# A change to a kernel

A Trainium2 kernel in raw Bass. Each change is traced through the code before it is run; then its result is given, and at the end why.

## The inputs

From the reference program:

~~~python
kernel_name = 'mk_decoder_postln_d1_seqx_r8_f940e2'
~~~

The reference program's inputs, by name, type and shape:

~~~text
x: float32 [16, 128, 256]
fside_S2_0: float32 [128]
ctx_2048: float32 [16, 128, 256]
L0_attn_wq: float32 [256, 256]
L0_attn_wk: float32 [256, 256]
L0_attn_wv: float32 [256, 256]
L0_attn_wo: float32 [256, 256]
L0_attn_fq1_w: float32 [16, 16]
L0_attn_fq1_b: float32 [16]
L0_attn_fq2_w: float32 [16, 16]
L0_attn_fq2_b: float32 [16]
L0_attn_fk1_w: float32 [16, 16]
L0_attn_fk1_b: float32 [16]
L0_attn_fk2_w: float32 [16, 16]
L0_attn_fk2_b: float32 [16]
L0_attn_norm_w: float32 [16]
L0_xattn_k: float32 [16, 256]
L0_ffn_gate_W_packed: int32 [2048, 128]
L0_ffn_gate_scales: float32 [2048, 8]
L0_ffn_up_W_packed: int32 [2048, 128]
L0_ffn_up_scales: float32 [2048, 8]
L0_ffn_down_W_packed: int32 [256, 1024]
L0_ffn_down_scales: float32 [256, 64]
~~~

## The kernel

This version passes the check below. Parts that the changes do not touch are left out, as marked.

~~~python
import concourse.bass as bass
from concourse import mybir
from contextlib import ExitStack
F32 = mybir.dt.float32
F32R = mybir.dt.float32r
I32 = mybir.dt.int32
F16 = mybir.dt.float16
ALU = mybir.AluOpType
ACT = mybir.ActivationFunctionType
AX = mybir.AxisListType
P = 128
B, S, D = 16, 128, 256
H, DK = 16, 16
NB = 4
G = B // NB
T = NB * S
KT = D // P
HT = 8
CH, CI = 16, 8
F = 2048
NT = F // P
QC = 256
NQ = F // QC
NTOEP = 4
NU_S = KT * NB
LN_EPS = 1e-5
RMS_EPS = 1e-5
STEPS = 10
def count(eng, sem, per_group, g, k):
    value = per_group * g + k
    if isinstance(value, int) and value <= 0:
        return
    eng.wait_ge(sem, value)
def nothing(*_):
    pass
def decoder_layer(nc, x, xT, ctx, ctxT, wq, wk, wvT, woT, fT, bias, skip, toep,
# ... lines 37 to 42 left out
    with ExitStack() as stack:
        def sb(name, shape, dt=F32):
            return stack.enter_context(nc.sbuf_tensor(name, shape, dt))
        def sem(name):
            return stack.enter_context(nc.semaphore(name))
# ... lines 48 to 50 left out
        wo_sb = sb("wo_sb", [P, KT, D])
        ffn_hi = sb("ffn_hi", [P, 3, 2, F], F32R)
        ffn_lo = sb("ffn_lo", [P, 3, 2, F], F32R)
        toep_sb = sb("toep_sb", [P, NTOEP, 2 * P])
        ident = sb("ident", [P, P])
# ... lines 56 to 64 left out
        with ExitStack() as early:
            def sbe(name, shape, dt=F32):
                return early.enter_context(nc.sbuf_tensor(name, shape, dt))
# ... lines 68 to 98 left out
        front_ps = stack.enter_context(nc.psum_tensor("front_bank", [P, 4, T], F32))
        psum = [None] * 4 + [stack.enter_context(nc.psum_tensor(f"bank{i}", [P, T], F32)) for i in range(4, 8)]
        fb = [front_ps[:, i, :] for i in range(4)]
        def o_part(mt):
            return front_ps[:, :, 256 + mt * S:256 + (mt + 1) * S]
        def factor_part(mt):
            return front_ps[:, :, mt * S:(mt + 1) * S]
        def by_seq(tile, mt):
            return tile[:, mt, :].rearrange("p (b t) -> p b t", t=S)
        gate_ps, up_ps = psum[4], psum[5]
        down_ps = psum[6:8]
        skip_ps = x2T_ps = psum[4:6]
        def sems(*names):
            return [sem(n) for n in names]
        ld_fold, ld_wo, ld_factors, ld_small, ld_xT, ld_x, ld_ctxT, ld_ctx, stored = sems(
            "ld_fold", "ld_wo", "ld_factors", "ld_small", "ld_xT", "ld_x", "ld_ctxT", "ld_ctx", "stored")
        ld_w = sems("ld_w_even", "ld_w_odd")
        ld_toep = sems(*[f"ld_toep{i}" for i in range(NTOEP)])
        fold_mm, proj_mm, v_mm, s_mm, o_mm, ms_mm, rT_mm, wo_mm, x1T_mm = sems(
            "fold_mm", "proj_mm", "v_mm", "s_mm", "o_mm", "ms_mm", "rT_mm", "wo_mm", "x1T_mm")
        y_mm, cT_mm, skip_mm, x2T_mm, gate_mm, up_mm, down_mm = sems(
            "y_mm", "cT_mm", "skip_mm", "x2T_mm", "gate_mm", "up_mm", "down_mm")
        foldhi_ready, foldlo_ready, wvhi_ready, wvlo_ready, xhi_ready, xlo_ready = sems(
            "foldhi_ready", "foldlo_ready", "wvhi_ready", "wvlo_ready", "xhi_ready", "xlo_ready")
        q2_ready, v_ready, sq_ready, wide_ready, rT_ready, x1T_ready = sems(
            "q2_ready", "v_ready", "sq_ready", "wide_ready", "rT_ready", "x1T_ready")
        x2hi_ready, gelu_ready, ihi_ready, whi_ready = sems(
            "x2hi_ready", "gelu_ready", "ihi_ready", "whi_ready")
        dve_const, bd_ready, qk_ready, sm_ready, on_ready, z_ready, conv_ready = sems(
            "dve_const", "bd_ready", "qk_ready", "sm_ready", "on_ready", "z_ready", "conv_ready")
        ms_ready, newton_step, rms_ready, half_ready, sk_ready, x2lo_ready, inter_ready, ilo_ready = sems(
            "ms_ready", "newton_step", "rms_ready", "half_ready", "sk_ready", "x2lo_ready", "inter_ready", "ilo_ready")
        shifted, masked, deq_ready, wlo_ready = sems("shifted", "masked", "deq_ready", "wlo_ready")
        y_ready, st_ready, mv_ready, ve_ready, ln_ready = (
            sems(*[f"{n}{i}" for i in (1, 2, 3)]) for n in ("y_ready", "st_ready", "mv_ready", "ve_ready", "ln_ready"))
        x1_ready, x2_ready, res_ready = ln_ready
        spread_ready = sems("spread_even_ready", "spread_odd_ready")
        filled, const_ready, pool_mask, kv_ready, prod_ready = sems(
            "filled", "const_ready", "pool_mask", "kv_ready", "prod_ready")
        last_mm, last_stored = sems("last_mm", "last_stored")
        rstd_ready = sems("rstd_ready1", "rstd_ready2", "rstd_ready3")
        raw_w = sb("raw_w", [P, 2, QC], I32)
        raw_s = sb("raw_s", [P, 2, QC])
        code = sb("code", [P, 2, QC], I32)
        code_f16 = code[:].bitcast(F16)[:, :, 1::2]
        weight = sb("weight", [P, 2, 2, QC])
        x2T_hi = sb("x2T_hi", [P, 2, T], F32R)
        x2T_lo = sb("x2T_lo", [P, 2, T], F32R)
        inter_hi = sb("inter_hi", [P, 2, T], F32R)
        raw_q = ctxT_sb
        raw_k = x1T_sb
        f_bd = gate_q[:].rearrange("p k (b s) -> p (k b) s", s=P)[:, 0:4, :]
        raw_wq = raw_q[:].rearrange("p k (a n) -> p (k a) n", n=D)[:, 0:KT, :]
        raw_wk = raw_k[:].rearrange("p k (a n) -> p (k a) n", n=D)[:, 0:KT, :]
        def channels(tile, kt, h):
            return tile[:, kt, :].rearrange("p (b c) -> p b c", c=S)[:, :, h * CI:(h + 1) * CI]
        def pairs(tile, i):
            return tile[:, i, :].rearrange("p (k b j i) -> p k b j i", k=KT, b=NB, i=CI)
        units = [(m, c) for c in range(NQ) for m in range(3)]
        NU = len(units)
        packed = [(gate_p, gate_s), (up_p, up_s), (down_p, down_s)]
        scores = [("score", u) for u in range(NU_S + 1)]
        conv = [("conv", h) for h in range(CH)]
        slots = [[] for _ in range(NT)]
        for n in range(4):
            slots[n] = scores[2 * n:2 * n + 2]
        pause = ("pause", 0)
        slots[4] = [scores[NU_S], ("squares", 0), ("squares", 1)]
        slots[5] = [("sums", 0), ("sums", 1), ("rms", 0)]
        slots[6] = [pause, pause, ("wide", 0)]
        slots[7] = [("factor", 0), pause, pause]
        slots[8] = [("outproj", 0), ("outproj", 1), pause]
        slots[9] = [("norm", 0), pause, ("x1T", 0)]
        slots[10] = [pause, pause, conv[0]]
        for n in range(5):
            slots[11 + n] = conv[3 * n + 1:3 * n + 4]
        def with_piece(name, k):
            return name in ("rms", "wide", "factor", "norm") or name == "score" and k < NU_S
        SECOND = [(0, 1, 0) if 3 <= s <= 9 else (0, 0, 0) for s in range(NT)]
        START = 1
        FIRST = START + 4 + sum(with_piece(*stage) for slot in slots for stage in slot)
        UNITS_FIRST = FIRST + 2
        def schedule(eng, turn, front, gate, up, down, unpack, finish):
            pieces = iter(range(NU + 2))
            def beside(times=1):
                for _ in range(times):
                    for n in pieces:
                        unpack(n)
                        break
            def run(g, stages):
                for name, k in stages:
                    if name in front:
                        front[name](g, k)
            def slot(prev, g, s, times=(0, 0, 0)):
                each = -(-len(slots[s]) // 3)
                for i, part in enumerate((gate, up, down)):
                    beside(times[i])
                    part(prev, s)
                    if g is not None:
                        run(g, slots[s][i * each:(i + 1) * each])
            beside(START)
            turn(None, None, 0, lambda pair: beside(1))
            for s in range(NT):
                for stage in slots[s]:
                    run(0, [stage])
                    if with_piece(*stage):
                        beside()
            turn(None, 0, 1, lambda pair: beside(pair // 2))
            for s in range(NT):
                slot(0, 1, s, SECOND[s])
            with eng.Fori(2, G) as g:
                turn(g - 2, g - 1, g)
                for s in range(NT):
                    slot(g - 1, g, s)
            turn(G - 2, G - 1, None)
            for s in range(NT):
                slot(G - 1, None, s)
            finish()
        def spread_waits(eng, g, u):
            mt, b = u // NB, u % NB
            count(eng, qk_ready, 4, g, 2 * mt + 1)
            if u >= 4:
                count(eng, s_mm, NU_S, g, u - 3)
            elif u < 2:
                count(eng, y_mm, 16, g, 0)
                count(eng, conv_ready, 16, g, 0)
            return mt, b
        block = stack.enter_context(nc.Block())
        @block.sync
        def _(sp):
            def load_xT(g, tok):
                count(sp, v_mm, 2, g, 0)
                sp.dma_start(xT_sb[:], xT_v[:, :, bass.ds(tok, T)]).then_inc(ld_xT, 16)
            def load(g):
                tok, seq = (g * T, g * NB) if isinstance(g, int) else (sp.snap(g * T), sp.snap(g * NB))
                if not isinstance(g, int) or g:
                    load_xT(g, tok)
                if isinstance(g, int):
                    sp.wait_ge(*((z_ready, 16 * g) if g else (fold_mm, 4)))
                else:
                    count(sp, stored, 16, g, -16)
                sp.dma_start(ctxT_sb[:], ctxT_v[:, :, bass.ds(tok, T)]).then_inc(ld_ctxT, 16)
                count(sp, x2_ready, NB, g, 0)
                sp.dma_start(x_sb[:], x_v[:, bass.ds(seq, NB), :]).then_inc(ld_x, 16)
                sp.dma_start(ctx_sb[:], ctx_v[:, bass.ds(seq, NB), :]).then_inc(ld_ctx, 16)
            sp.dma_start(raw_wq, wq.rearrange("(k p) n -> p k n", p=P)).then_inc(ld_fold, 16)
            sp.dma_start(raw_wk, wk.rearrange("(k p) n -> p k n", p=P)).then_inc(ld_fold, 16)
            load_xT(0, 0)
            def fetch(u):
                m, c = units[u]
                codes, scales = packed[m]
                sp.dma_start(raw_w[:, u % 2, :], codes[:, c * QC:(c + 1) * QC]).then_inc(ld_w[u % 2], 16)
                src = scales[:, c * QC:(c + 1) * QC].unsqueeze(1).broadcast_to([HT, P // HT, QC])
                sp.dma_start(raw_s[:, u % 2, :], src).then_inc(ld_w[u % 2], 16)
            fetch(0)
            fetch(1)
            load(0)
            for u in range(2, len(units)):
                if u == UNITS_FIRST:
                    load(1)
                sp.wait_ge(deq_ready, u - 1)
                fetch(u)
            with sp.Fori(2, G) as g:
                load(g)
            for j in range(2):
                sp.wait_ge(res_ready, NB * (G - 1) + 2 * j + 2)
                pair = slice(2 * j, 2 * j + 2)
                at = (G - 1) * NB + 2 * j
                sp.dma_start(out_v[:, at:at + 2, :], res_sb[:, pair]).then_inc(last_stored, 16)
            sp.wait_ge(stored, 16 * (G - 1))
            sp.wait_ge(last_stored, 32)
        @block.gpsimd
        def _(pool):
            nc.gpsimd.memset(ident[:], 0.0).then_inc(filled, 1)
            nc.gpsimd.memset(causal[:], 1.0).then_inc(filled, 1)
            nc.gpsimd.memset(head_one[:], 1.0).then_inc(filled, 1)
            nc.gpsimd.memset(skip_mat[:], 1.0).then_inc(filled, 1)
            nc.gpsimd.memset(minus_half[:], -0.5).then_inc(filled, 1)
            nc.gpsimd.memset(v_sb[:], 0.0).then_inc(filled, 1)
            pool.wait_ge(filled, 6)
            masks = ((head_one, HT, DK), (skip_mat, CH, CI))
            for tile, n, w in masks:
                nc.gpsimd.affine_select(out=tile[:], in_=tile[:], compare_op=ALU.is_ge, fill=0.0, base=0,
                                        pattern=[[-w, n], [0, w]], channel_multiplier=1).then_inc(pool_mask, 1)
            pool.wait_ge(pool_mask, 2)
            for tile, n, w in masks:
                nc.gpsimd.affine_select(out=tile[:], in_=tile[:], compare_op=ALU.is_ge, fill=0.0, base=w - 1,
                                        pattern=[[w, n], [0, w]], channel_multiplier=-1).then_inc(const_ready, 1)
            nc.gpsimd.affine_select(out=ident[:], in_=ident[:], compare_op=ALU.not_equal, fill=1.0,
                                    base=0, pattern=[[-1, P]], channel_multiplier=1).then_inc(const_ready, 1)
            nc.gpsimd.affine_select(out=causal[:], in_=causal[:], compare_op=ALU.is_ge, fill=0.0,
                                    base=0, pattern=[[1, P]], channel_multiplier=-1).then_inc(const_ready, 1)
            pool.wait_ge(dve_const, 8)
            def rstd(g, ln):
                for j in range(2):
                    count(pool, ve_ready[ln], 2, g, j + 1)
                    nc.gpsimd.tensor_tensor(ve[:, ln, 2 * j:2 * j + 2], ve[:, ln, 2 * j:2 * j + 2],
                                            minus_half[:].broadcast_to([P, 2]), ALU.pow).then_inc(rstd_ready[ln], 1)
            def spread(g, u):
                mt, b = spread_waits(pool, g, u)
                nc.gpsimd.tensor_tensor(q_two[:, u % 4, 0:2],
                                        qT_sb[:, mt, b * S:(b + 1) * S].unsqueeze(1).broadcast_to([P, 2, S]),
                                        half_sel[:].unsqueeze(2).broadcast_to([P, 2, S]),
                                        ALU.mult).then_inc(spread_ready[1], 1)
            def score(g, u):
                if u + 2 < NU_S and u % 2:
                    spread(g, u + 2)
            def norm(g, _):
                rstd(g, 0)
            def x1T(g, _):
                products(g, 0)
            def skip_products(g, j):
                count(pool, x1_ready, NB, g, NB)
                count(pool, ld_ctx, 16, g, 16)
                count(pool, s_mm, NU_S, g, NU_S)
                nc.gpsimd.tensor_tensor(prod_sb[:, j, :], x_sb[:, 2 * j:2 * j + 2].rearrange("p b f -> p (b f)"),
                                        ctx_sb[:, 2 * j:2 * j + 2].rearrange("p b f -> p (b f)"), ALU.mult)\
                    .then_inc(prod_ready, 1)
            def conv(g, h):
                if h < CH - 1:
                    products(g, h + 1)
                if h in (CH - 4, CH - 2):
                    skip_products(g, h // 2 + 2 - CH // 2)
            def products(g, h):
                if h == 0:
                    count(pool, ld_ctxT, 16, g, 16)
                    count(pool, s_mm, NU_S, g, NU_S)
                if h >= 2:
                    count(pool, y_mm, 16, g, h - 1)
                for kt in range(KT):
                    if h == 0:
                        count(pool, x1T_ready, 2, g, kt + 1)
                    v_i = channels(x1T_sb, kt, h).unsqueeze(2).broadcast_to([P, NB, CI, CI])
                    c_j = channels(ctxT_sb, kt, h).unsqueeze(3).broadcast_to([P, NB, CI, CI])
                    nc.gpsimd.tensor_tensor(pairs(kv_sb, h % 2)[:, kt], v_i, c_j, ALU.mult).then_inc(kv_ready, 1)
            def turn(done, prev, g, beside=nothing):
                if prev is not None:
                    rstd(prev, 1)
                if g is not None:
                    for pair in range(4):
                        beside(pair)
                    spread(g, 1)
                if done is not None:
                    rstd(done, 2)
                    at = done * NB if isinstance(done, int) else pool.snap(done * NB)
                    count(pool, res_ready, NB, done, NB)
                    pool.dma_start(out_v[:, bass.ds(at, NB), :], res_sb).then_inc(stored, 16)
            schedule(pool, turn, {"score": score, "norm": norm, "x1T": x1T, "conv": conv}, nothing, nothing, nothing, nothing,
                     lambda: rstd(G - 1, 2))
        @block.scalar
        def _(act):
            def split_x(g):
                for kt in range(KT):
                    count(act, ld_xT, 16, g, 16)
                    nc.scalar.activation(xT_hi[:, kt, :], xT_sb[:, kt, :], ACT.Copy)\
                        .then_inc(xhi_ready, 1)
            act.dma_start(f_small[:], fT.rearrange("n p e -> p n e")).then_inc(ld_factors, 16)
            act.dma_start(b_small[:, 0:5], bias).then_inc(ld_small, 16)
            act.dma_start(skip_sb[:], skip).then_inc(ld_small, 16)
            act.dma_start(wv_sb[:], wvT.rearrange("(k p) n -> p k n", p=P)).then_inc(ld_wo, 16)
            act.dma_start(wo_sb[:], woT.rearrange("(k p) n -> p k n", p=P)).then_inc(ld_wo, 16)
            for i in range(4):
                if i == 2:
                    split_x(0)
                act.wait_ge(fold_mm, i + 1)
                nc.scalar.activation(fold_hi[:, i].rearrange("p k n -> p (k n)"), fb[i][:, :], ACT.Copy)\
                    .then_inc(foldhi_ready, 1)
            act.wait_ge(ld_wo, 32)
            nc.scalar.activation(wv_hi[:], wv_sb[:], ACT.Copy).then_inc(wvhi_ready, 1)
            act.wait_ge(filled, 6)
            act.wait_ge(bd_ready, 1)
            def unpack(step):
                n = step - 1
                if 0 <= n < NU:
                    m, c = units[n]
                    act.wait_ge(deq_ready, n + 1)
                    nc.scalar.activation(ffn_hi[:, m, :, c * QC:(c + 1) * QC], weight[:, n % 2], ACT.Copy)\
                        .then_inc(whi_ready, 1)
            def proj(g, p):
                is_q = p % 4 == 0
                count(act, proj_mm, 8, g, p + 1)
                count(act, qk_ready, 4, g, p // 2 - 1)
                if p < 4:
                    count(act, cT_mm, 2, g, 0)
                nc.scalar.activation(gate_q[:, (p // 2) % 2, :], fb[0][:, :], ACT.Identity,
                                     scale=DK ** -0.5 if is_q else 1.0,
                                     bias=b_small[:, 5:6] if is_q else b_small[:, 3:4]).then_inc(q2_ready, 1)
            def vproj(g, j):
                count(act, v_mm, 2, g, j + 1)
                count(act, o_mm, NU_S, g, 0)
                nc.scalar.activation(
                    v_sb[:, 2 * j:2 * j + 2].rearrange("p b t (w e) -> p (b t) w e", e=DK)[:, :, 0:3:2, :],
                    fb[2 + j][:, :].rearrange("p (n w e) -> p n w e", w=2, e=DK), ACT.Copy).then_inc(v_ready, 1)
            def spread(g, u):
                mt, b = spread_waits(act, g, u)
                for k in range(2):
                    last = nc.scalar.activation(q_two[:, u % 4, k], qT_sb[:, mt, b * S:(b + 1) * S],
                                                ACT.Copy, scale=half_sel[:, k:k + 1])
                last.then_inc(spread_ready[0], 1)
            def score(g, u):
                if u + 2 < NU_S and u % 2 == 0:
                    spread(g, u + 2)
            def squares(g, mt):
                count(act, o_mm, NU_S, g, NU_S)
                count(act, spread_ready[0], NU_S // 2, g, 2 * mt + 2)
                count(act, spread_ready[1], NU_S // 2, g, 2 * mt + 2)
                nc.scalar.activation(by_seq(rms_sb, mt), o_part(mt), ACT.Square).then_inc(sq_ready, 1)
            def wide(g, _):
                count(act, ms_mm, 2, g, 2)
                count(act, rms_ready, 1, g, 1)
                nc.scalar.activation(rms_sb[:].rearrange("p k (n e) -> p (k n) e", e=DK),
                                     inv_rms[:].unsqueeze(2).broadcast_to([P, NB * H, DK]), ACT.Copy)\
                    .then_inc(wide_ready, 1)
            def factor(g, _):
                count(act, rT_mm, 2, g, 2)
                for mt in range(KT):
                    nc.scalar.activation(by_seq(fac_sb, mt), factor_part(mt), ACT.Copy).then_inc(rT_ready, 1)
            def x1T(g, _):
                for j in range(KT):
                    count(act, x1T_mm, 2, g, j + 1)
                    nc.scalar.activation(x1T_sb[:, j, :], fb[2 + j][:, :], ACT.Copy).then_inc(x1T_ready, 1)
            def load_filter(g, h):
                if h < NTOEP - 1:
                    count(act, y_mm, 16, g, 0)
                else:
                    count(act, y_mm, 16, g, h - NTOEP + 1)
                act.dma_start(toep_sb[:, h % NTOEP, :], toep[h]).then_inc(ld_toep[h % NTOEP], 16)
            def conv(g, h):
                if h + NTOEP - 1 < CH:
                    load_filter(g, h + NTOEP - 1)
            def norm(g, _):
                for h in range(NTOEP - 1):
                    load_filter(g, h)
            def turn(done, prev, g, beside=nothing):
                if g is not None:
                    if not isinstance(g, int) or g:
                        split_x(g)
                    for p in range(0, 8, 2):
                        proj(g, p)
                        beside(p // 2)
                    spread(g, 0)
                    vproj(g, 0)
                if prev is not None:
                    for w in range(2):
                        count(act, x2T_mm, 2, prev, w + 1)
                        nc.scalar.activation(x2T_hi[:, w, :], x2T_ps[w][:, :], ACT.Copy).then_inc(x2hi_ready, 1)
                if g is not None:
                    vproj(g, 1)
            def gelu(g, n):
                count(act, gate_mm, NT, g, n + 1)
                if n >= 2:
                    count(act, down_mm, NT, g, n - 1)
                nc.scalar.activation(inter[:, n % 2, :], gate_ps[:, :], ACT.Gelu_apprx_tanh).then_inc(gelu_ready, 1)
            def inner_hi(g, n):
                count(act, inter_ready, NT, g, n + 1)
                if n >= 2:
                    count(act, down_mm, NT, g, n - 1)
                nc.scalar.activation(inter_hi[:, n % 2, :], inter[:, n % 2, :], ACT.Copy).then_inc(ihi_ready, 1)
            schedule(act, turn, {"score": score, "squares": squares, "wide": wide, "factor": factor, "x1T": x1T,
                                 "norm": norm, "conv": conv},
                     gelu, inner_hi, nothing, unpack, nothing)
        @block.vector
        def _(dve):
            def split_x(g):
                for kt in range(KT):
                    count(dve, xhi_ready, 2, g, kt + 1)
                    nc.vector.tensor_tensor(xT_lo[:, kt, :], xT_sb[:, kt, :],
                                            xT_hi[:, kt, :].bitcast(F32), ALU.subtract).then_inc(xlo_ready, 1)
            dve.wait_ge(ld_factors, 16)
            dve.wait_ge(const_ready, 4)
# ... lines 469 to 477 left out
            nc.vector.tensor_scalar(b_small[:, 5:6], b_small[:, 1:2], DK ** -0.5, None, ALU.mult).then_inc(bd_ready, 1)
            dve.wait_ge(ld_wo, 32)
            nc.vector.tensor_scalar(wo_sb[:], wo_sb[:], b_small[:, 4:5], None, ALU.mult).then_inc(dve_const, 1)
            for i in range(4):
                if i == 2:
                    split_x(0)
                dve.wait_ge(foldhi_ready, i + 1)
                nc.vector.tensor_tensor(fold_lo[:, i].rearrange("p k n -> p (k n)"), fb[i][:, :],
                                        fold_hi[:, i].rearrange("p k n -> p (k n)").bitcast(F32), ALU.subtract)\
                    .then_inc(foldlo_ready, 1)
            dve.wait_ge(wvhi_ready, 1)
            nc.vector.tensor_tensor(wv_lo[:], wv_sb[:], wv_hi[:].bitcast(F32), ALU.subtract)\
                .then_inc(wvlo_ready, 1)
            dve.wait_ge(dve_const, 8)
            def unpack(n):
                if n < NU:
                    dve.wait_ge(ld_w[n % 2], 32 * (n // 2 + 1))
                    if n:
                        dve.wait_ge(deq_ready, n)
                    for w in range(2):
                        nc.vector.tensor_scalar(code[:, w], raw_w[:, n % 2], 28 - 4 * w, 3, ALU.logical_shift_left,
                                                ALU.arith_shift_right).then_inc(shifted, 1)
                q = n - 2
                if 0 <= q < NU:
                    m, c = units[q]
                    dve.wait_ge(whi_ready, q + 1)
                    nc.vector.tensor_tensor(ffn_lo[:, m, :, c * QC:(c + 1) * QC], weight[:, q % 2],
                                            ffn_hi[:, m, :, c * QC:(c + 1) * QC].bitcast(F32), ALU.subtract)\
                        .then_inc(wlo_ready, 1)
                if n < NU:
                    dve.wait_ge(shifted, 2 * n + 2)
                    nc.vector.tensor_scalar(code[:], code[:], -0x72000000, None, ALU.bitwise_and).then_inc(masked, 1)
                    if n >= 2:
                        dve.wait_ge(wlo_ready, n - 1)
                    dve.wait_ge(masked, n + 1)
                    nc.vector.scalar_tensor_tensor(weight[:, n % 2], code_f16, 2.0 ** 14,
                                                   raw_s[:, n % 2].unsqueeze(1).broadcast_to([P, 2, QC]),
                                                   ALU.mult, ALU.mult).then_inc(deq_ready, 1)
            def proj(g, p):
                mt, is_q = p // 4, p % 4 == 1
                count(dve, proj_mm, 8, g, p + 1)
                count(dve, q2_ready, 4, g, p // 2 + 1)
                if is_q:
                    count(dve, on_ready, 2, g, 0)
                else:
                    count(dve, skip_mm, 2, g, 0)
                nc.vector.scalar_tensor_tensor((qT_sb if is_q else kT_sb)[:, mt, :], fb[1][:, :],
                                               b_small[:, 0:1] if is_q else b_small[:, 2:3],
                                               gate_q[:, (p // 2) % 2, :], ALU.add, ALU.mult).then_inc(qk_ready, 1)
            def score(g, u):
                if u == NU_S:
                    return
                count(dve, s_mm, NU_S, g, u + 1)
                count(dve, o_mm, NU_S, g, u)
                nc.vector.tensor_tensor(sc_sb.rearrange("p (r k) c -> p r k c", k=2),
                                        front_ps[:, :, 0:2 * P].rearrange("p r (k c) -> p r k c", c=P),
                                        causal[:].unsqueeze(1).unsqueeze(1).broadcast_to([P, 4, 2, P]), ALU.mult)\
                    .then_inc(sm_ready, 1)
            def rms(g, _):
                count(dve, ms_mm, 2, g, 2)
                if not isinstance(g, int) or g:
                    count(dve, wide_ready, 1, g, 0)
                nc.vector.tensor_scalar(mean_sq[:], fb[0][:, 0:NB * H], 1.0 / DK, RMS_EPS, ALU.mult, ALU.add)\
# ... lines 541 to 556 left out
            def factor(g, _):
                count(dve, o_mm, NU_S, g, NU_S)
                count(dve, rT_ready, 2, g, 2)
                for mt in range(KT):
                    nc.vector.tensor_tensor(by_seq(o_sb, mt), o_part(mt), by_seq(fac_sb, mt), ALU.mult)\
                        .then_inc(on_ready, 1)
            def stats(g, ln, tile, j):
# ... lines 564 to 567 left out
                if j == 0:
                    return
                for b in (0, 1):
                    nc.vector.bn_aggr(mv[:, ln, b, :], st[:, ln, b, :]).then_inc(mv_ready[ln], 1)
# ... lines 572 to 578 left out
            def normalise(g, ln, tile, into):
                for b in range(NB):
                    if b % 2 == 0:
                        count(dve, rstd_ready[ln], 2, g, b // 2 + 1)
                    nc.vector.tensor_scalar(into[:, b, :], tile[:, b, :], mv[:, ln, b, 0:1], ve[:, ln, b:b + 1],
                                            ALU.subtract, ALU.mult).then_inc(ln_ready[ln], 1)
            def outproj(g, j):
                count(dve, wo_mm, 2, g, j + 1)
                count(dve, ld_x, 16, g, 16)
                both = x_sb[:, 2 * j:2 * j + 2].rearrange("p b f -> p (b f)")
                nc.vector.tensor_tensor(both, fb[j][:, :], both, ALU.add).then_inc(y_ready[0], 1)
                count(dve, y_ready[0], 2, g, j + 1)
                stats(g, 0, x_sb, j)
            def norm(g, _):
                normalise(g, 0, x_sb, x_sb)
            def conv(g, h):
                if h:
                    conv_sum(g, h - 1)
# ... lines 597 to 610 left out
            def x2_half(g, j):
                both = x_sb[:, 2 * j:2 * j + 2].rearrange("p b f -> p (b f)")
                ctx2 = ctx_sb[:, 2 * j:2 * j + 2].rearrange("p b f -> p (b f)")
                count(dve, skip_mm, 2, g, j + 1)
                nc.vector.tensor_tensor(ctx2, skip_ps[j][:, :], ctx2, ALU.mult).then_inc(sk_ready, 1)
                count(dve, cT_mm, 2, g, j + 1)
                nc.vector.tensor_tensor(both, fb[2 + j][:, :], both, ALU.add).then_inc(half_ready, 1)
            def x2_rest(g, j):
                both = x_sb[:, 2 * j:2 * j + 2].rearrange("p b f -> p (b f)")
                ctx2 = ctx_sb[:, 2 * j:2 * j + 2].rearrange("p b f -> p (b f)")
                count(dve, half_ready, 2, g, j + 1)
                count(dve, sk_ready, 2, g, j + 1)
                nc.vector.tensor_tensor(both, both, ctx2, ALU.add).then_inc(y_ready[1], 1)
                count(dve, y_ready[1], 2, g, j + 1)
                stats(g, 1, x_sb, j)
            def total(done):
                count(dve, down_mm, NT, done, NT)
                for j in range(2):
                    nc.vector.tensor_tensor(res_sb[:, 2 * j:2 * j + 2].rearrange("p b f -> p (b f)"), down_ps[j][:, :],
                                            x2_sb[:, 2 * j:2 * j + 2].rearrange("p b f -> p (b f)"), ALU.add)\
                        .then_inc(y_ready[2], 1)
            def turn(done, prev, g, beside=nothing):
                if prev is not None:
                    conv_sum(prev, CH - 1)
                if g is not None:
                    if not isinstance(g, int) or g:
                        split_x(g)
                if done is not None:
# ... lines 639 to 666 left out
                if prev is not None:
                    for w in range(2):
                        count(dve, x2hi_ready, 2, prev, w + 1)
                        nc.vector.tensor_tensor(x2T_lo[:, w, :], x2T_ps[w][:, :], x2T_hi[:, w, :].bitcast(F32),
                                                ALU.subtract).then_inc(x2lo_ready, 1)
                if done is not None:
                    normalise(done, 2, res_sb, res_sb)
            def split(g, n):
                count(dve, ihi_ready, NT, g, n + 1)
                if n >= 2:
                    count(dve, down_mm, NT, g, n - 1)
                nc.vector.tensor_tensor(inter_lo[:, n % 2, :], inter[:, n % 2, :], inter_hi[:, n % 2, :].bitcast(F32),
                                        ALU.subtract).then_inc(ilo_ready, 1)
            def inner(g, n):
                count(dve, up_mm, NT, g, n + 1)
                count(dve, gelu_ready, NT, g, n + 1)
                nc.vector.tensor_tensor(inter[:, n % 2, :], up_ps[:, :], inter[:, n % 2, :], ALU.mult).then_inc(inter_ready, 1)
            def finish():
# ... lines 685 to 703 left out
                for b in range(NB):
                    dve.wait_ge(rstd_ready[2], 2 * g + b // 2 + 1)
                    nc.vector.tensor_scalar(res_sb[:, b, :], res_sb[:, b, :], mv[:, 2, b, 0:1], ve[:, 2, b:b + 1],
                                            ALU.subtract, ALU.mult).then_inc(res_ready, 1)
            schedule(dve, turn, {"score": score, "rms": rms, "factor": factor, "outproj": outproj, "norm": norm,
                                 "conv": conv}, nothing, inner, split, unpack, finish)
        @block.tensor
        def _(pe):
# ... lines 712 to 723 left out
            def keep_busy(g, times):
                if isinstance(g, int) and g == 0:
                    for _ in range(times):
                        nc.tensor.matmul(down_ps[1][:, :], fold_hi[:, 0, 0, 0:P], xT_hi[:, 0, :],
                                         start=True, stop=True, skip_group_check=True)
            def split_mm(ps, w_hi, w_lo, x_hi, x_lo, start, stop):
                nc.tensor.matmul(ps, w_hi, x_lo, start=start, stop=False, skip_group_check=True)
                nc.tensor.matmul(ps, w_lo, x_hi, start=False, stop=False, skip_group_check=True)
                return nc.tensor.matmul(ps, w_hi, x_hi, start=False, stop=stop, skip_group_check=True)
            def proj(g, p):
                mt, is_k, first = p // 4, p % 4 // 2, p % 2
                if p == 0:
                    count(pe, z_ready, 16, g, 0)
                if isinstance(g, int) and g == 0:
                    pe.wait_ge(foldlo_ready, 2 if p < 2 else 4)
                if first:
                    count(pe, qk_ready, 4, g, p // 2)
                else:
                    count(pe, q2_ready, 4, g, p // 2)
                i = 2 * is_k + (0 if first else 1)
                cols = slice(mt * P, (mt + 1) * P)
                for kt in range(KT):
                    if p == 0:
                        count(pe, xlo_ready, 2, g, kt + 1)
                    last = split_mm(fb[first][:, :], fold_hi[:, i, kt, cols], fold_lo[:, i, kt, cols],
                                    xT_hi[:, kt, :], xT_lo[:, kt, :], kt == 0, kt == KT - 1)
                last.then_inc(proj_mm, 1)
            def vproj(g, j):
                if j == 0:
                    count(pe, half_ready, 2, g, 0)
                    if isinstance(g, int) and g == 0:
                        pe.wait_ge(wvlo_ready, 1)
                for b in (2 * j, 2 * j + 1):
                    for kt in range(KT):
                        toks = slice(b * S, (b + 1) * S)
                        last = split_mm(fb[2 + j][:, (b % 2) * D:(b % 2 + 1) * D], xT_hi[:, kt, toks],
                                        xT_lo[:, kt, toks], wv_hi[:, kt, :], wv_lo[:, kt, :],
                                        kt == 0, kt == KT - 1)
                last.then_inc(v_mm, 1)
            def score(g, u):
                if u:
                    v = u - 1
                    mt, b = v // NB, v % NB
                    if v == 0:
                        count(pe, v_ready, 2, g, 2)
                    count(pe, sm_ready, NU_S, g, v + 1)
                    for odd in range(2):
                        for pair in range(4):
                            last = nc.tensor.matmul(
                                front_ps[32 * pair:32 * pair + 32, b, 256 + mt * S:256 + (mt + 1) * S],
                                v_sb[:, b, 4 * mt + pair, DK * odd:DK * odd + 2 * DK],
                                sc_sb[:, 2 * pair + odd, :], start=odd == 0, stop=odd == 1)
                    last.then_inc(o_mm, 1)
                if u < NU_S:
                    mt, b = u // NB, u % NB
                    if u == 0:
                        count(pe, qk_ready, 4, g, 4)
                        count(pe, v_ready, 2, g, 2)
                    count(pe, spread_ready[u % 2], NU_S // 2, g, u // 2 + 1)
                    for r in range(4):
                        rows = slice(32 * r, 32 * r + 32)
                        last = nc.tensor.matmul(front_ps[:, r, 0:2 * P].rearrange("p (k c) -> p k c", c=P),
                                                kT_sb[rows, mt, b * S:(b + 1) * S], q_two[rows, u % 4, 0:2],
                                                start=True, stop=True)
                    last.then_inc(s_mm, 1)
                keep_busy(g, 8 if u < NU_S else 4)
            def sums(g, mt):
                count(pe, sq_ready, 2, g, 2)
                for b in range(NB):
                    at = b * H + mt * HT
                    last = nc.tensor.matmul(fb[0][:, at:at + HT], rms_sb[:, mt, b * S:(b + 1) * S], head_sel[:],
                                            start=True, stop=True)
                last.then_inc(ms_mm, 1)
                if mt == KT - 1:
                    keep_busy(g, 15)
            def factor(g, _):
                count(pe, wide_ready, 1, g, 1)
                wide = rms_sb[:].rearrange("p k t -> p (k t)")
                for mt in range(KT):
                    for b in range(NB):
                        at = b * D + mt * P
                        last = nc.tensor.transpose(front_ps[:, b, mt * S:(mt + 1) * S], wide[:, at:at + P], ident[:])
                    last.then_inc(rT_mm, 1)
                keep_busy(g, 8)
            def outproj(g, j):
                count(pe, on_ready, 2, g, 2)
                for b in (2 * j, 2 * j + 1):
                    for kt in range(KT):
                        last = nc.tensor.matmul(fb[j][:, (b % 2) * D:(b % 2 + 1) * D],
                                                o_sb[:, kt, b * S:(b + 1) * S], wo_sb[:, kt, :],
                                                start=kt == 0, stop=kt == KT - 1)
                last.then_inc(wo_mm, 1)
                if j:
                    keep_busy(g, 10)
            def x1T(g, _):
                for b in range(NB):
                    count(pe, x1_ready, NB, g, b + 1)
                    for j in range(KT):
                        last = nc.tensor.transpose(fb[2 + j][:, b * S:(b + 1) * S], x_sb[:, b, j * P:(j + 1) * P],
                                                   ident[:])
                        if b == NB - 1:
                            last.then_inc(x1T_mm, 1)
                keep_busy(g, 4)
            def conv(g, h):
                count(pe, ld_toep[h % NTOEP], 16 * CH // NTOEP, g, 16 * (h // NTOEP + 1))
                count(pe, kv_ready, 32, g, 2 * h + 1)
                if h >= 2:
                    count(pe, z_ready, 16, g, h - 1)
                n = NB * CI * CI
                diag, off = toep_sb[:, h % NTOEP, 0:P], toep_sb[:, h % NTOEP, P:2 * P]
                kv = kv_sb[:, h % 2, :]
                nc.tensor.matmul(fb[h % 2][:, 0:n], diag, kv[:, 0:n], start=True, stop=True)
                nc.tensor.matmul(fb[h % 2][:, n:2 * n], off, kv[:, 0:n], start=True, stop=False)
                count(pe, kv_ready, 32, g, 2 * h + 2)
                nc.tensor.matmul(fb[h % 2][:, n:2 * n], diag, kv[:, n:2 * n], start=False, stop=True).then_inc(y_mm, 1)
            def conv_out(g):
                for j in range(2):
                    count(pe, prod_ready, 2, g, j + 1)
                    nc.tensor.matmul(skip_ps[j][:, :], skip_mat[:].rearrange("p h i -> p (h i)"), prod_sb[:, j, :],
                                     start=True, stop=True).then_inc(skip_mm, 1)
                count(pe, conv_ready, 16, g, 16)
                for j in range(2):
                    for b in (2 * j, 2 * j + 1):
                        for lt in range(KT):
                            at = (b % 2) * D + lt * P
                            last = nc.tensor.transpose(fb[2 + j][:, at:at + P], conv_sb[:, lt, b, :], ident[:])
                    last.then_inc(cT_mm, 1)
            def x2T(g):
                count(pe, sk_ready, 2, g, 2)
                for b in range(NB):
                    count(pe, x2_ready, NB, g, b + 1)
                    for w in range(2):
                        last = nc.tensor.transpose(x2T_ps[w][:, b * S:(b + 1) * S], x2_sb[:, b, w::2], ident[:])
                        if b == NB - 1:
                            last.then_inc(x2T_mm, 1)
            def turn(done, prev, g, beside=nothing):
                if done is not None:
                    down(done, NT - 1)
                if prev is not None:
                    conv_out(prev)
                if g is not None:
                    for p in range(8):
                        proj(g, p)
                    vproj(g, 0)
                if prev is not None:
                    x2T(prev)
                if g is not None:
                    vproj(g, 1)
            def weights_ready(g, n, m):
                if isinstance(g, int) and g == 0 and n % 2 == 0:
                    pe.wait_ge(wlo_ready, 3 * (n // 2) + m)
            def down(g, n, pair_done=None):
                weights_ready(g, n, 3)
                count(pe, ihi_ready, NT, g, n + 1)
                count(pe, ilo_ready, NT, g, n + 1)
                cols = slice(n // 2 * D, (n // 2 + 1) * D)
                for b in range(NB):
                    toks = slice(b * S, (b + 1) * S)
                    last = split_mm(down_ps[b // 2][:, (b % 2) * D:(b % 2 + 1) * D],
                                    inter_hi[:, n % 2, toks], inter_lo[:, n % 2, toks],
                                    ffn_hi[:, 2, n % 2, cols], ffn_lo[:, 2, n % 2, cols],
                                    n == 0 and b % 2 == 0, n == NT - 1)
                    if pair_done is not None and b % 2:
                        last.then_inc(pair_done, 1)
                if pair_done is None:
                    last.then_inc(down_mm, 1)
            def times_x2(g, n, m, ps, free, done):
                weights_ready(g, n, m + 1)
                if n:
                    count(pe, free, NT, g, n)
                cols = slice(n * P, (n + 1) * P)
                for w in range(2):
                    if n == 0 and m == 0:
                        count(pe, x2hi_ready, 2, g, w + 1)
                        count(pe, x2lo_ready, 2, g, w + 1)
                    last = split_mm(ps[:, :], ffn_hi[:, m, w, cols], ffn_lo[:, m, w, cols],
                                    x2T_hi[:, w, :], x2T_lo[:, w, :], w == 0, w == 1)
                last.then_inc(done, 1)
            def gate(g, n):
                times_x2(g, n, 0, gate_ps, gelu_ready, gate_mm)
            def up(g, n):
                times_x2(g, n, 1, up_ps, inter_ready, up_mm)
            def down_before(g, n):
                if n:
                    down(g, n - 1)
            schedule(pe, turn, {"score": score, "sums": sums, "factor": factor, "outproj": outproj, "x1T": x1T,
                                "conv": conv}, gate, up, down_before, nothing, lambda: down(G - 1, NT - 1, last_mm))
def kernel(**inputs):
    import numpy as np
# ... lines 913 to 919 left out
    def by_input(packed):
        t = packed.reshape(NT // 2, P, 2, -1).transpose(3, 0, 2, 1)
        return t.reshape(t.shape[0], -1)
    def down_rows(packed):
        t = packed.T.reshape(NT // 2, -1, D).transpose(1, 0, 2)
        return t.reshape(t.shape[0], -1)
    arrays = {
        "x": a["x"],
# ... lines 928 to 934 left out
        "fT": np.stack([np.tile(a[f"attn_{n}_w"].T, (heads, 1)) for n in ("fq1", "fq2", "fk1", "fk2")]),
        "bias": np.stack([np.tile(a[n], heads) for n in ("attn_fq1_b", "attn_fq2_b", "attn_fk1_b", "attn_fk2_b",
# ... lines 937 to 948 left out
    aps = {n: nc.dram_tensor(f"in_{n}", v.shape, mybir.dt.from_np(v.dtype), kind="ExternalInput").ap()
           for n, v in arrays.items()}
    out = nc.dram_tensor("out_0", (B, S, D), F32, kind="ExternalOutput").ap()
    decoder_layer(nc, **aps, out=out)
    r = run_bass_kernel_spmd(nc, [{f"in_{n}": v for n, v in arrays.items()}], core_ids=[0])
    return r.results[0]["out_0"]
~~~

## The check

Each version is built for the chip and then run in the instruction-level simulator with its race detector on. The run must end, and the outputs must be finite and agree with the reference within bounds. A version can fail by a data race, a semaphore race, a deadlock, NaN or inf, wrong values, a read of memory that it has not written, or a refusal by the build. The simulator fills memory that was never written with NaN and refuses most reads of bytes that still belong to an earlier tile.

## Change 1, to the kernel above

~~~diff
--- before.py
+++ after.py
@@ -128,7 +128,7 @@
             "dve_const", "bd_ready", "qk_ready", "sm_ready", "on_ready", "z_ready", "conv_ready")
         ms_ready, newton_step, rms_ready, half_ready, sk_ready, x2lo_ready, inter_ready, ilo_ready = sems(
             "ms_ready", "newton_step", "rms_ready", "half_ready", "sk_ready", "x2lo_ready", "inter_ready", "ilo_ready")
-        shifted, masked, deq_ready, wlo_ready = sems("shifted", "masked", "deq_ready", "wlo_ready")
+        shifted, masked, deq_ready, wlo_ready, wlo_pool = sems("shifted", "masked", "deq_ready", "wlo_ready", "wlo_pool")
         y_ready, st_ready, mv_ready, ve_ready, ln_ready = (
             sems(*[f"{n}{i}" for i in (1, 2, 3)]) for n in ("y_ready", "st_ready", "mv_ready", "ve_ready", "ln_ready"))
         x1_ready, x2_ready, res_ready = ln_ready
@@ -178,6 +178,15 @@
         START = 1
         FIRST = START + 4 + sum(with_piece(*stage) for slot in slots for stage in slot)
         UNITS_FIRST = FIRST + 2
+        FIRST_SCORE = START + 4
+        def with_mask(q):
+            return FIRST_SCORE <= q + 1 < FIRST_SCORE + NU_S
+        def low_parts(eng, k):
+            beside_masks = sum(with_mask(q) for q in range(k))
+            if k > beside_masks:
+                eng.wait_ge(wlo_ready, k - beside_masks)
+            if beside_masks:
+                eng.wait_ge(wlo_pool, beside_masks)
         def schedule(eng, turn, front, gate, up, down, unpack, finish):
             pieces = iter(range(NU + 2))
             def beside(times=1):
@@ -301,8 +310,17 @@
                                         half_sel[:].unsqueeze(2).broadcast_to([P, 2, S]),
                                         ALU.mult).then_inc(spread_ready[1], 1)
             def score(g, u):
-                if u + 2 < NU_S and u % 2:
+                if u + 2 < NU_S and u % 2 and not (isinstance(g, int) and g == 0):
                     spread(g, u + 2)
+            def unpack(step):
+                q = step - 1
+                if with_mask(q):
+                    m, c = units[q]
+                    pool.wait_ge(s_mm, step - FIRST_SCORE + 1)
+                    pool.wait_ge(whi_ready, q + 1)
+                    nc.gpsimd.tensor_tensor(ffn_lo[:, m, :, c * QC:(c + 1) * QC], weight[:, q % 2],
+                                            ffn_hi[:, m, :, c * QC:(c + 1) * QC].bitcast(F32), ALU.subtract)\
+                        .then_inc(wlo_pool, 1)
             def norm(g, _):
                 rstd(g, 0)
             def x1T(g, _):
@@ -343,7 +361,7 @@
                     at = done * NB if isinstance(done, int) else pool.snap(done * NB)
                     count(pool, res_ready, NB, done, NB)
                     pool.dma_start(out_v[:, bass.ds(at, NB), :], res_sb).then_inc(stored, 16)
-            schedule(pool, turn, {"score": score, "norm": norm, "x1T": x1T, "conv": conv}, nothing, nothing, nothing, nothing,
+            schedule(pool, turn, {"score": score, "norm": norm, "x1T": x1T, "conv": conv}, nothing, nothing, nothing, unpack,
                      lambda: rstd(G - 1, 2))
         @block.scalar
         def _(act):
@@ -394,9 +412,9 @@
                 for k in range(2):
                     last = nc.scalar.activation(q_two[:, u % 4, k], qT_sb[:, mt, b * S:(b + 1) * S],
                                                 ACT.Copy, scale=half_sel[:, k:k + 1])
-                last.then_inc(spread_ready[0], 1)
+                last.then_inc(spread_ready[u % 2], 1)
             def score(g, u):
-                if u + 2 < NU_S and u % 2 == 0:
+                if u + 2 < NU_S and (u % 2 == 0 or isinstance(g, int) and g == 0):
                     spread(g, u + 2)
             def squares(g, mt):
                 count(act, o_mm, NU_S, g, NU_S)
@@ -498,7 +516,7 @@
                         nc.vector.tensor_scalar(code[:, w], raw_w[:, n % 2], 28 - 4 * w, 3, ALU.logical_shift_left,
                                                 ALU.arith_shift_right).then_inc(shifted, 1)
                 q = n - 2
-                if 0 <= q < NU:
+                if 0 <= q < NU and not with_mask(q):
                     m, c = units[q]
                     dve.wait_ge(whi_ready, q + 1)
                     nc.vector.tensor_tensor(ffn_lo[:, m, :, c * QC:(c + 1) * QC], weight[:, q % 2],
@@ -508,7 +526,7 @@
                     dve.wait_ge(shifted, 2 * n + 2)
                     nc.vector.tensor_scalar(code[:], code[:], -0x72000000, None, ALU.bitwise_and).then_inc(masked, 1)
                     if n >= 2:
-                        dve.wait_ge(wlo_ready, n - 1)
+                        low_parts(dve, n - 1)
                     dve.wait_ge(masked, n + 1)
                     nc.vector.scalar_tensor_tensor(weight[:, n % 2], code_f16, 2.0 ** 14,
                                                    raw_s[:, n % 2].unsqueeze(1).broadcast_to([P, 2, QC]),
@@ -871,7 +889,7 @@
                     vproj(g, 1)
             def weights_ready(g, n, m):
                 if isinstance(g, int) and g == 0 and n % 2 == 0:
-                    pe.wait_ge(wlo_ready, 3 * (n // 2) + m)
+                    low_parts(pe, 3 * (n // 2) + m)
             def down(g, n, pair_done=None):
                 weights_ready(g, n, 3)
                 count(pe, ihi_ready, NT, g, n + 1)
~~~

### Trace

1. Hunks in diff order.
 - The `sems` line adds a semaphore `wlo_pool`.
 - `FIRST_SCORE`, `with_mask` and `low_parts` are added. They touch the waits on `wlo_ready` and `wlo_pool`.
 - Pool `score` no longer calls `spread` when g is the integer 0. Pool gains `unpack`, which reads `weight` and `ffn_hi`, writes `ffn_lo`, waits on `s_mm` and `whi_ready`, and increments `wlo_pool`.
 - The Pool `schedule` call passes `unpack`.
 - Scalar `spread` increments `spread_ready[u % 2]` instead of `[0]`. Scalar `score` spreads every u+2 in group 0. The buffer is `q_two`.
 - Vector `unpack` skips masked units and waits through `low_parts`.
 - PE `weights_ready` waits through `low_parts`.

2. Piece numbers. `START = 1` gives piece 0. The first `turn` calls `beside` four times (pieces 1 to 4). The first loop over slots then runs a piece after each score u < 8, so score u is followed by piece 5+u, pieces 5 to 12. `FIRST_SCORE = START + 4 = 5`, and `5 <= q + 1 < 13` gives q = 4..11, eight units. Pool `turn` calls `beside(pair)` four times and runs the same `run`/`beside` loop, so its pieces carry the same numbers as those of Scalar and Vector. With NU = 24 there are 26 pieces: 17 in group 0, 2 in the second turn (0+0+1+1), and 7 in `SECOND`. The numbering holds.

3. Do the counts of `low_parts` agree with the producers? Vector increments `wlo_ready` for q = 0..3 and 12..23 in order, and Pool increments `wlo_pool` for q = 4..11 in order.
 - k=1: `wlo_ready >= 1`.
 - k=5: `wlo_ready >= 4`, `wlo_pool >= 1`.
 - k=12: 4 and 8.
 - k=24: 16 and 8.
 Each semaphore has one producing engine and each value names the right unit.

4. Is `weight` safe? Vector at n=6 overwrites `weight[:, 0]`, which held unit 4. It first runs `low_parts(dve, 5)`, which waits for `wlo_pool >= 1`, Pool's read of unit 4. At n=13 it needs `wlo_pool >= 8`, Pool's read of unit 11. Unit 12's low part is Vector's own, at n=14, before `low_parts(dve, 13)`. Pool reads `ffn_hi` and `weight` after `pool.wait_ge(whi_ready, q + 1)`, and Scalar's producer of `ffn_hi` waited on `deq_ready`. PE reads `ffn_lo` after `low_parts(pe, 3 * (n // 2) + m)`, for example k=6 giving 4 and 2. These accesses are ordered.

5. Is the new Pool instruction legal? `ffn_lo`, `weight` and `ffn_hi` are SBUF tensors; Pool has no PSUM port, but none is touched. The shapes are [P, 2, 256] for all three, fp32 width, a subtract like the Vector one it replaces. The Trainium skill does not say anything against an F32R output from this engine. No space grows.

6. Could the new waits form a cycle? Pool piece 5 waits for `s_mm >= 1` and `whi_ready >= 5`. Scalar's piece 5 increments the fifth `whi_ready` after `deq_ready >= 5`, which Vector's piece 4 gives during its turn. PE score 0 needs `spread_ready[0] >= 1`, from Scalar's turn. Vector piece 6 waits for Pool piece 5, and by then Vector has finished score 1, so `s_mm` is at 2. A middle trip: Scalar score 5 spreads u=7 and waits `s_mm >= 4`. That is PE score 3, which needs `sm_ready` for v=2 (Vector score 2, after Vector piece 6) and u=3's spread, issued at Scalar score 1. The last trip: Pool piece 12 waits `s_mm >= 8` and `whi_ready >= 12`, while PE score 7 waits on Scalar's u=7 spread, before Scalar piece 12. Every chain runs backwards in trip number, so no cycle appears.

7. The spreads in group 0. Producers now are:
 - u=0: Scalar `turn`, `spread_ready[0]`.
 - u=1: Pool `turn` (`spread(g, 1)`, unchanged), `spread_ready[1]`.
 - u=2, 4, 6: Scalar, `spread_ready[0]`.
 - u=3, 5, 7: Scalar, `spread_ready[1]`.
 The totals are 4 and 4, so `NU_S // 2` per group still balances. But `spread_ready[1]` now has two incrementing engines. PE score 1 runs `count(pe, spread_ready[u % 2], NU_S // 2, g, u // 2 + 1)`, which is `spread_ready[1] >= 1`, and then reads `q_two[rows, 1, 0:2]`, written by Pool.

8. Can Scalar's u=3 increment arrive before Pool's u=1? `spread_waits` for u=3 gives mt=0 and requires only `qk_ready >= 1`; the branch `u >= 4` does not apply, and `elif u < 2` does not either. Before it, Scalar runs the turn, `spread(0, 0)`, `vproj`, `spread(0, 2)`, then piece 5, which waits `deq_ready >= 5`. These depend on PE's projections and on Vector's `deq_ready` chain up to unit 4. That chain asks `low_parts(dve, 3)` at n=4, with no Pool term. PE's score 0 waits on `spread_ready[0]` only. The left-out part of Vector's `turn` is not seen, but the printed waits give no edge from Pool's u=1 to Scalar's u=3.

9. Does something on Pool's side close it? Pool's `spread(0, 1)` waits `qk_ready >= 1` and runs after Pool's earlier constants. Scalar waits for none of that multiplication. The Trainium skill's big-picture page states that engines have their own instruction streams and synchronise only through semaphores, so nothing forces Pool's increment first. Thus `spread_ready[1] >= 1` can be met by either of two unordered increments: Pool's for `q_two[:, 1]` or Scalar's for `q_two[:, 3]`. If Scalar's comes first, PE reads slot 1 before Pool has written it. In the earlier version each of the two semaphores had one engine behind it, so value 1 named u=1.

10. Later values. PE u=3 needs 2, which takes both increments. Scalar u=5 waits `s_mm >= 2`, so PE score 1 has passed. `squares` waits for 4 at mt=1, all of them. Group 1: Pool's u=1 waits `y_mm >= 16` and `conv_ready >= 16`, far after Scalar's u=7, so no further mix arises there. Only the value 1 in group 0 is ambiguous.

11. Weighing. The weight handover to Pool is sound by `low_parts`, and no deadlock was found. The one fault is that the wait for `spread_ready[1] >= 1` has two unordered sources. With usual timing Pool's spread lands first, so values may well be right; the unread write of `q_two[:, 1]` is the consequence and not the root. The race detector is expected to object to the semaphore first, a data race on `q_two` being the second possibility. The forecast is a semaphore race.

Verdict before the run: it fails with a semaphore race (chance of passing: 8 in 100).

### Result

The version failed with a semaphore race.

~~~text
SemaphoreRace: PE (I-2975) waits for semaphore $183 spread_odd_ready >= 1, which can be met by Pool (I-192) (incremented it to 1) and also by Activation (I-595) (incremented it to 2): on hardware the wait may pass after either.
~~~

## Trying a fix

Steps 7 to 9 found this fault. The PE wait for spread_odd_ready >= 1 counts Pool's u=1 increment, but Activation's u=3 increment, shown as 2, has no order after it. Scalar's u=3 must follow Pool's increment; one wait there supplies that and keeps the new division of work.

~~~diff
--- before.py
+++ after.py
@@ -416,4 +416,6 @@
             def score(g, u):
                 if u + 2 < NU_S and (u % 2 == 0 or isinstance(g, int) and g == 0):
+                    if u == 1:
+                        act.wait_ge(spread_ready[1], 1)
                     spread(g, u + 2)
             def squares(g, mt):
~~~

Only group 0 reaches the new wait, and only Pool can meet it, since Scalar's odd increments follow it. They then come after the increment that PE counted. The new risk is a deadlock, but Pool's u=1 needs only qk_ready >= 1 and unmasked pieces before it, nothing from Scalar score 1. Pool's group 1 increment follows y_mm >= 16. A second fault hidden in the low-part handover remains possible, though its counts agree. Chance of passing: 88 in 100.

The patched version passed the check.

The run confirms that the printed order satisfies the check; the patched version was not run on a chip. The added wait cures the fault: Scalar's u=3 spread now follows Pool's u=1 increment. It gives up the freedom of Scalar's u=3 spread, and of what Scalar runs after it, to go ahead before Pool's u=1 spread is done. "needs only qk_ready >= 1 and unmasked pieces before it" is false: Pool also passes its setup waits first, among them `pool.wait_ge(dve_const, 8)`.

## Why change 1 failed

The rule, which comes from the message, is that unordered increments may not both be able to meet one wait. In the passing kernel Scalar fed only `spread_ready[0]` and Pool only `spread_ready[1]`, so each semaphore had one source.

A run on a chip could go wrong as step 9 describes. In the simulated run Pool came first; the other order was not run.

The trace in hindsight. The forecast was right. Steps 7 to 9 decided it, and they hold but for one phrase. Recounted: 17 + 2 + 7 = 26 pieces, masked units 4 to 11, and 4 increments on each spread semaphore hold. Step 8's "waits on `spread_ready[0]` only" is false as written: PE's score 0 also waits for `qk_ready` and `v_ready`; Pool increments neither, so the step's conclusion holds. Steps 2, 6 and 8 rest partly on Vector's `turn`, of which lines are left out; only step 8 says so. The first result settles that no edge there orders Pool's u=1 before Scalar's u=3. The patched version keeps the `wlo_pool` handover and passes, which settles in the simulator the doubts of steps 3 to 6 about counts, operand legality and deadlock; on a chip they are not run.

To carry over. When work moves to another engine and its increments go to a semaphore that a remaining producer still uses, check each wait value on it: an increment that the wait does not count must be ordered after that wait or after the increments that it counts, or the value no longer names its buffer.
